# Statistics path of the gated sparsifier: one-byte scratch, whole-tile squares, negated mean, and a new per-sample order of work on all compute engines

A Trainium2 kernel in raw Bass, reviewed for correctness before it was run.

## The reference

~~~python
import numpy as np
import jax
import jax.numpy as jnp
def _softmax(x, axis=-1):
    return jax.nn.softmax(x, axis=axis)
def _gelu(x):
    return jax.nn.gelu(x, approximate=True)
def _silu(x):
    return jax.nn.silu(x)
def _sigmoid(x):
    return jax.nn.sigmoid(x)
def _layernorm(x, axis=-1, eps=1e-5):
    m = jnp.mean(x, axis=axis, keepdims=True)
    v = jnp.var(x, axis=axis, keepdims=True)
    return (x - m) / jnp.sqrt(v + eps)
def _scatter_add(tgt, idx, src, axis=0):
    return tgt.at[idx].add(src)
def _segment_sum(src, seg, n):
    return jax.ops.segment_sum(src, seg, n)
kernel_name = 'mk_conv_preact_d1_conv_nchw512_abde29'
def setup_inputs(seed: int = 0):
    np.random.seed(seed)
    _w = jnp.asarray
    def _rec_inputs():
        import jax
        import jax.numpy as jnp
        _gk = jax.random.key(seed)
        x = -8.268e-05 + 0.9999 * jax.random.normal(jax.random.fold_in(_gk, 1), (32, 512, 56, 56), jnp.float32)
        return x
    x = _rec_inputs()
    def _L0_conv_setup():
        import jax, jax.numpy as jnp
        import numpy as np
        B, C, H, W = (32, 512, 56, 56)
        key = jax.random.key(seed)
        k1, k2, k3 = jax.random.split(key, 3)
        x = jax.random.normal(k1, (B, C, H, W), dtype=jnp.float32)
        scale = 1.0 / np.sqrt(C)
        W1 = jax.random.normal(k2, (C, C), dtype=jnp.float32) * scale
        W3 = jax.random.normal(k3, (C, C), dtype=jnp.float32) * scale
        return {'x': x, 'W1': W1, 'W3': W3}
    _L0_conv_all = _L0_conv_setup()
    _L0_conv_in = {k: v for k, v in _L0_conv_all.items() if k in ('W1', 'W3', )}
    del _L0_conv_all
    return {
        "x": x,
        "L0_conv_W1": _L0_conv_in["W1"],
        "L0_conv_W3": _L0_conv_in["W3"],
    }
def reference(x, L0_conv_W1, L0_conv_W3):
    import jax
    import jax.numpy as jnp
    def _L0_conv_ref(x, W1, W3):
        import jax, jax.numpy as jnp
        import numpy as np
        B, C, H, W = (32, 512, 56, 56)
        x = jax.nn.relu(x)
        avg_region = jnp.mean(x, axis=(2, 3), keepdims=True)
        peak_region = jnp.max(x, axis=(2, 3), keepdims=True)
        x = jnp.where(peak_region - avg_region < 0.5, 0.0, x)
        cmax = jnp.max(x, axis=1, keepdims=True)
        cmean = jnp.mean(x, axis=1, keepdims=True)
        bb = 1.0 - jnp.exp(-jnp.abs(cmax - cmean))
        x = bb * x
        x_max = jnp.max(x, axis=(2, 3), keepdims=True)
        pooled = jnp.mean(x, axis=(2, 3))
        control1 = jax.nn.sigmoid(pooled @ W1.T)[:, :, None, None]
        control3 = jax.nn.relu(pooled @ W3.T)
        control3 = jnp.where(control3 < 1.0, 1.2, control3)[:, :, None, None]
        thres = control1 * control3 * x_max
        return jnp.where(x < thres, 0.0, x)
    def _gn(v, G=32, eps=1e-5):
        B_, C_, H_, W_ = v.shape
        g = v.reshape(B_, G, C_ // G, H_, W_)
        m = jnp.mean(g, axis=(2, 3, 4), keepdims=True)
        s = jnp.var(g, axis=(2, 3, 4), keepdims=True)
        return ((g - m) / jnp.sqrt(s + eps)).reshape(v.shape)
    def _ln_c(v, eps=1e-6):
        m = jnp.mean(v, axis=1, keepdims=True)
        s = jnp.var(v, axis=1, keepdims=True)
        return (v - m) / jnp.sqrt(s + eps)
    def _ln_t(v, eps=1e-5):
        m = jnp.mean(v, axis=-1, keepdims=True)
        s = jnp.var(v, axis=-1, keepdims=True)
        return (v - m) / jnp.sqrt(s + eps)
    def _to_tokens(v):
        B_, C_, H_, W_ = v.shape
        return v.reshape(B_, C_, H_ * W_).transpose(0, 2, 1)
    def _from_tokens(t, like):
        B_, C_, H_, W_ = like.shape
        return t.transpose(0, 2, 1).reshape(B_, C_, H_, W_)
    x = x + _L0_conv_ref(_gn(x), L0_conv_W1, L0_conv_W3)
    return x
_drawn_inputs = setup_inputs
def setup_inputs(seed=0):
    import zlib
    import numpy as np
    out = dict(_drawn_inputs(seed))
    spreads = {}
    factors = {'L0_conv_W3': 7.162}
    for name, (base, spread) in spreads.items():
        noise = np.random.default_rng([zlib.crc32(name.encode()), seed]).standard_normal(out[name].shape)
        drawn = base * np.exp(spread * noise) if base else spread * noise
        out[name] = jnp.asarray(drawn.astype(out[name].dtype))
    for name, factor in factors.items():
        out[name] = (out[name] * factor).astype(out[name].dtype)
    return out
~~~

## The kernel before

This version passed the check below.

~~~python
from contextlib import ExitStack
import concourse.bass as bass
from concourse import mybir
F32 = mybir.dt.float32
BF16 = mybir.dt.bfloat16
I32 = mybir.dt.int32
ALU = mybir.AluOpType
ACT = mybir.ActivationFunctionType
AX = mybir.AxisListType
P = 128
GROUPS = 32
GN_EPS = 1e-5
PEAK_MARGIN = 0.5
CONTROL_FLOOR = 1.0
CONTROL_DEFAULT = 1.2
SUBSET = 96
XCHUNK = 448
MEAN_ROW = 512
XR = 3
IN_PLACE = (0, 1)
KEPT_X = (2, 3)
LOAD_ORDER = (2, 0, 1, 3)
RELU_ORDER = (0, 1, 2, 3)
KEEP_ORDER = (0, 1, 2, 3)
class Steps:
    def __init__(self, eng, sem):
        self.eng, self.sem, self.done = eng, sem, 0
    def step(self, ins):
        self.done += 1
        ins.then_inc(self.sem, 1)
    def wait(self, back=0):
        if self.done > back:
            self.eng.wait_ge(self.sem, self.done - back)
def gated_sparsifier(nc, x, w1, w3, out):
    B, C, H, W = x.shape
    HW = H * W
    T = C // P
    HALF = HW // 2
    PER_GROUP = C // GROUPS
    NBLK = -(-HW // P)
    LAST_W = HW - P * (NBLK - 1)
    NT = -(-NBLK // 2)
    NX = HW // XCHUNK
    NM = -(-HW // MEAN_ROW)
    MEAN_COLS = MEAN_ROW // P
    GROUP_T = (0, 3, 6, 9, NT)
    NG = len(GROUP_T) - 1
    GBLK = [min(2 * t, NBLK) for t in GROUP_T]
    GPIX = [min(P * b, HW) for b in GBLK]
    GMAX = max(GPIX[g + 1] - GPIX[g] for g in range(NG))
    SUMS = ((0, 2), (2, 3), (3, 4))
    NS = len(SUMS)
    assert T == 4 and NBLK == 25 and LAST_W == 64 and NX * XCHUNK == HW and NM == 7 and GMAX == 832
    x_tiles = x.rearrange("b (t p) h w -> b p t (h w)", p=P)
    out_tiles = out.rearrange("b (t p) h w -> b p t (h w)", p=P)
    with ExitStack() as ctx:
        def sb(name, shape, dt=F32):
            return ctx.enter_context(nc.sbuf_tensor(name, shape, dt))
        def ps(name, shape):
            return ctx.enter_context(nc.psum_tensor(name, shape, F32))
        def sem(name):
            return ctx.enter_context(nc.semaphore(name))
        xs = sb("xs", [P, XR, T, HW])
        rs = sb("rs", [P, 2, len(KEPT_X), HW])
        wt = sb("wt", [P, 2, T, C])
        junk = sb("junk", [P, HALF], BF16)
        rows = sb("rows", [P, C])
        control_sb = rows[:, :]
        mean_rows = rows[:, 0:MEAN_ROW]
        ident = sb("ident", [P, P])
        group_avg = sb("group_avg", [P, P])
        group_pick = sb("group_pick", [P, P])
        group_of = sb("group_of", [P, 8])
        row_group = sb("row_group", [P, 8])
        row_tile = sb("row_tile", [P, T])
        sel = sb("sel", [P, T, 32])
        chan_avg = sb("chan_avg", [P, 63])
        row_pick = sb("row_pick", [P, NM])
        row_part = sb("row_part", [P, 2])
        ones = sb("ones", [P, 1])
        half_neg = sb("half_neg", [P, T])
        squares = sb("squares", [P, 2, T])
        row_sum = sb("row_sum", [P, 1])
        row_mean = sb("row_mean", [P, T])
        gst = sb("gst", [P, 2, T])
        gsq = sb("gsq", [P, T])
        gvar = sb("gvar", [P, T])
        geps = sb("geps", [P, T])
        rstd = sb("rstd", [P, T])
        mrs = sb("mrs", [P, T])
        shift = sb("shift", [P, T])
        rsum = sb("rsum", [P, T])
        peak = sb("peak", [P, T])
        margin = sb("margin", [P, T])
        fails = sb("fails", [P, T])
        flag = sb("flag", [1, 1], I32)
        fpeak = sb("fpeak", [P, T])
        fmargin = sb("fmargin", [P, T])
        fkeep = sb("fkeep", [P, T])
        max_and_mean = sb("max_and_mean", [P, NM * MEAN_COLS, 2])
        diff = sb("diff", [P, NBLK])
        absd = sb("absd", [P, NBLK])
        bb = sb("bb", [P, NBLK])
        ymax_parts = sb("ymax_parts", [P, T, NG])
        ymax = sb("ymax", [P, T])
        pooled = sb("pooled", [P, T, NS])
        logits = sb("logits", [P, 2 * T])
        exp_neg = sb("exp_neg", [P, T])
        den = sb("den", [P, T])
        control1 = sb("control1", [P, T])
        c3_high = sb("c3_high", [P, T])
        c3_low = sb("c3_low", [P, T])
        control3 = sb("control3", [P, T])
        control = sb("control", [P, T])
        thres = sb("thres", [P, T])
        ps_turn = ps("ps_turn", [P, 2, 2, 512])
        ps_gate = ps("ps_gate", [P, 2, 1024])
        small0 = ps_gate[:, 0, GMAX:1024]
        small1 = ps_gate[:, 1, GMAX:1024]
        ps_mean_rows = ps_gate[:, 0, 512:512 + MEAN_ROW]
        ps_count = small0[0:1, P:P + 1]
        ps_group = small1[:, 0:2 * T].rearrange("p (a t) -> p a t", t=T)
        ps_logits = small1[:, 8:8 + 2 * T]
        ps_control = ps_logits.rearrange("p (m o) -> p m o", o=T)
        ps_means = small0[:, P + 4:P + 4 + NM * MEAN_COLS].rearrange("p (i j) -> p i j", j=NM)
        mean_in_place = max_and_mean[:, :, :].rearrange("p (j i) c -> p i j c", i=MEAN_COLS)[:, :, :, 1]
        ps_rowsum = ps_gate[:, 1, 0:XCHUNK]
        ps_control_rows = ps_gate[:, 0, 0:C]
        x_loaded = [[[sem(f"x_loaded_{p}_{t}_{h}") for h in range(2)] for t in range(T)] for p in range(XR)]
        x_stored = [[[sem(f"x_stored_{p}_{t}_{h}") for h in range(2)] for t in range(T)] for p in range(XR)]
        x_added = [[[sem(f"x_added_{p}_{t}_{h}") for h in range(2)] for t in range(len(IN_PLACE))]
                   for p in range(XR)]
        w_loaded = [sem("w1_loaded"), sem("w3_loaded")]
        pool_const = sem("pool_const")
        ident_ready = sem("ident_ready")
        const_step = sem("const_step")
        consts_ready = sem("consts_ready")
        w_turned = sem("w_turned")
        wt_ready = sem("wt_ready")
        act_step = sem("act_step")
        dve_step = sem("dve_step")
        pool_step = sem("pool_step")
        mask_step = sem("mask_step")
        sx_summed = sem("sx_summed")
        squared = sem("squared")
        row_mean_ready = sem("row_mean_ready")
        group_sums = sem("group_sums")
        group_copied = sem("group_copied")
        affine_ready = sem("affine_ready")
        relu_done = sem("relu_done")
        fails_ready = sem("fails_ready")
        count_ready = sem("count_ready")
        flag_ready = sem("flag_ready")
        r_final = sem("r_final")
        t_filled = sem("t_filled")
        t_read = sem("t_read")
        mean_rows_mm = sem("mean_rows_mm")
        mean_rows_copied = sem("mean_rows_copied")
        means_mm = sem("means_mm")
        means_ready = sem("means_ready")
        diffed = sem("diffed")
        bb_ready = sem("bb_ready")
        bb_rows = sem("bb_rows")
        gated = sem("gated")
        pooled_ready = sem("pooled_ready")
        control_rows = sem("control_rows")
        control_copied = sem("control_copied")
        logits_mm = sem("logits_mm")
        logits_ready = sem("logits_ready")
        exp_neg_ready = sem("exp_neg_ready")
        kept = sem("kept")
        added = sem("added")
        added_last = sem("added_last")
        def x_tile(s, t):
            return xs[:, s % XR, t, :]
        def r_tile(s, t):
            if t in IN_PLACE:
                return x_tile(s, t)
            return rs[:, s % 2, t - KEPT_X[0], :]
        def half(tile, h):
            return tile[:, HALF * h:HALF * (h + 1)]
        def dram_half(tiles, s, t, h):
            return tiles[s:s + 1, :, t, HALF * h:HALF * (h + 1)].rearrange("b p f -> (b p) f")
        def wait_loaded(eng, s, t):
            for h in range(2):
                eng.wait_ge(x_loaded[s % XR][t][h], 16 * (s // XR + 1))
        def gpix(tile, g, upto=None):
            return tile[:, GPIX[g]:GPIX[g + 1 if upto is None else upto]]
        block = ctx.enter_context(nc.Block())
        @block.sync
        def _(sp):
            def load(s, t, h, src=None):
                if s >= XR:
                    sp.wait_ge(x_stored[s % XR][t][h], 16 * (s // XR))
                sp.dma_start(half(x_tile(s, t), h), dram_half(x_tiles, s if src is None else src, t, h)
                             ).then_inc(x_loaded[s % XR][t][h], 16)
            def store(s, t, h):
                if s == B - 1:
                    sp.wait_ge(added_last, 2 * KEEP_ORDER.index(t) + h + 1)
                elif t in IN_PLACE:
                    sp.wait_ge(x_added[s % XR][t][h], 16 * (s // XR + 1))
                else:
                    sp.wait_ge(added, 4 * s + 2 * (t - KEPT_X[0]) + h + 1)
                sp.dma_start(dram_half(out_tiles, s, t, h), half(x_tile(s, t), h)
                             ).then_inc(x_stored[s % XR][t][h], 16)
            for t in LOAD_ORDER:
                for h in range(2):
                    load(0, t, h)
            for m, w in enumerate((w1, w3)):
                sp.dma_start(rs[:, 1, m, 0:T * C].rearrange("p (k c) -> p k c", k=T),
                             w.rearrange("(k p) c -> p k c", p=P)).then_inc(w_loaded[m], 16)
            for s in range(1, XR):
                for t in LOAD_ORDER:
                    for h in range(2):
                        load(s, t, h)
            for s in range(B - 1):
                nxt = s + XR
                def reload(t, h):
                    if nxt < B:
                        load(nxt, t, h)
                    elif nxt == B and t in IN_PLACE:
                        load(B, t, h, src=B - 1)
                store(s, 2, 0)
                store(s, 0, 0)
                store(s, 0, 1)
                store(s, 2, 1)
                store(s, 1, 0)
                store(s, 1, 1)
                reload(2, 0)
                store(s, 3, 0)
                reload(0, 0)
                reload(0, 1)
                reload(2, 1)
                store(s, 3, 1)
                reload(1, 0)
                reload(1, 1)
                reload(3, 0)
                reload(3, 1)
            for t in KEEP_ORDER:
                for h in range(2):
                    store(B - 1, t, h)
            for p in range(XR):
                for t in range(T):
                    for h in range(2):
                        sp.wait_ge(x_stored[p][t][h], 16 * ((B - 1 - p) // XR + 1))
        @block.tensor
        def _(pe):
            def turn(s, i):
                n = NT * s + i
                if n >= 2:
                    pe.wait_ge(t_read, n - 1)
                for b in range(2 * i, min(2 * i + 2, NBLK)):
                    w = min(P, HW - P * b)
                    for t in range(T):
                        mm = pe.transpose(ps_turn[0:w, n % 2, b - 2 * i, P * t:P * (t + 1)],
                                          r_tile(s, t)[:, P * b:P * b + w], ident[:, :])
                mm.then_inc(t_filled, 1)
            def mean_rows_of(s):
                if s > 0:
                    pe.wait_ge(gated, T * (NG * s - 1))
                for n in range(T * NM):
                    t, j, k = n // NM, n % NM, n % 4
                    w = min(MEAN_ROW, HW - MEAN_ROW * j)
                    mm = pe.matmul(ps_mean_rows[32 * k:32 * k + 32, 0:w], chan_avg[:, 31 - j:63 - j],
                                   r_tile(s, t)[:, MEAN_ROW * j:MEAN_ROW * j + w], start=(n < 4),
                                   stop=(n >= T * NM - 4), skip_group_check=True, tile_position=(0, 32 * k))
                mm.then_inc(mean_rows_mm, 1)
            def turn_means(s):
                pe.wait_ge(mean_rows_copied, s + 1)
                for i in range(MEAN_COLS):
                    mm = pe.matmul(ps_means[:, i, :], mean_rows[:, P * i:P * (i + 1)], row_pick[:, :],
                                   start=True, stop=True)
                mm.then_inc(means_mm, 1)
            def spread(s, g):
                n = NG * s + g
                if n >= 2:
                    pe.wait_ge(gated, T * (n - 1))
                pe.wait_ge(bb_ready, n + 1)
                for b in range(GBLK[g], GBLK[g + 1]):
                    w = min(P, HW - P * b)
                    first = P * (b - GBLK[g])
                    mm = pe.matmul(ps_gate[:, g % 2, first:first + w], bb[0:w, b:b + 1].to_broadcast([w, P]),
                                   ident[0:w, 0:w], start=True, stop=True)
                mm.then_inc(bb_rows, 1)
            def sum_x(s, tiles):
                if s > 1:
                    pe.wait_ge(gated, NG * T * (s - 1))
                for n in tiles:
                    t = LOAD_ORDER[n]
                    wait_loaded(pe, s, t)
                    for c in range(NX):
                        q = NX * n + c
                        k = q % 4
                        mm = pe.matmul(ps_rowsum[32 * k:32 * k + 32, :], sel[:, t, :],
                                       x_tile(s, t)[:, XCHUNK * c:XCHUNK * (c + 1)],
                                       start=(q < 4), stop=(q >= NX * T - 4),
                                       skip_group_check=True, tile_position=(0, 32 * k))
                if n == T - 1:
                    mm.then_inc(sx_summed, 1)
            def group_stats(s):
                pe.wait_ge(row_mean_ready, s + 1)
                if s > 1:
                    pe.wait_ge(logits_ready, s - 1)
                pe.matmul(ps_group[:, 0, :], group_pick[:, :], row_mean[:, :], start=True, stop=True)
                pe.wait_ge(squared, 2 * T * (s + 1))
                for h in range(2):
                    mm = pe.matmul(ps_group[:, 1, :], group_avg[:, :], squares[:, h, :], start=(h == 0),
                                   stop=(h == 1), skip_group_check=True)
                mm.then_inc(group_sums, 1)
            def count_fails(s):
                pe.wait_ge(fails_ready, s + 1)
                for t in range(T):
                    mm = pe.matmul(ps_count, fails[:, t:t + 1], ones[:, :], start=(t == 0), stop=(t == T - 1))
                mm.then_inc(count_ready, 1)
            def control_products(s):
                for k in range(T):
                    pe.wait_ge(pooled_ready, NS * T * s + T * (NS - 1) + k + 1)
                    for m in range(2):
                        first = 32 * (m + 2 * (k % 2))
                        mm = pe.matmul(ps_control_rows[first:first + NS, :], pooled[:, k, :], wt[:, m, k, :],
                                       start=(k < 2), stop=(k >= T - 2), skip_group_check=True,
                                       tile_position=(0, first))
                mm.then_inc(control_rows, 1)
            def control_logits(s):
                pe.wait_ge(control_copied, s + 1)
                for o in range(T):
                    mm = pe.matmul(ps_control[:, :, o], control_sb[:, P * o:P * (o + 1)], row_part[:, :],
                                   start=True, stop=True)
                mm.then_inc(logits_mm, 1)
            pe.wait_ge(consts_ready, 1)
            pe.wait_ge(ident_ready, 1)
            sum_x(0, range(T))
            group_stats(0)
            for m in range(2):
                pe.wait_ge(w_loaded[m], 16)
                for k in range(T):
                    n = T * m + k
                    if n >= 4:
                        pe.wait_ge(wt_ready, n - 3)
                    for c in range(T):
                        mm = pe.transpose(ps_turn[:, n // 2 % 2, n % 2, P * c:P * (c + 1)],
                                          rs[:, 1, m, C * c + P * k:C * c + P * (k + 1)], ident[:, :])
                    mm.then_inc(w_turned, 1)
            pe.wait_ge(wt_ready, 2 * T)
            count_fails(0)
            for s in range(B):
                pe.wait_ge(r_final, s + 1)
                turn(s, 0)
                turn(s, 1)
                turn(s, 2)
                if s > 0:
                    control_products(s - 1)
                    control_logits(s - 1)
                mean_rows_of(s)
                if s + 1 < B:
                    sum_x(s + 1, range(0, 2))
                turn_means(s)
                if s + 1 < B:
                    sum_x(s + 1, range(2, T))
                turn(s, 3)
                turn(s, 4)
                if s + 1 < B:
                    group_stats(s + 1)
                spread(s, 0)
                turn(s, 5)
                turn(s, 6)
                turn(s, 7)
                turn(s, 8)
                spread(s, 1)
                turn(s, 9)
                turn(s, 10)
                turn(s, 11)
                turn(s, 12)
                spread(s, 2)
                spread(s, 3)
                if s + 1 < B:
                    count_fails(s + 1)
            control_products(B - 1)
            control_logits(B - 1)
        @block.scalar
        def _(act):
            steps = Steps(act, act_step)
            junk_step = Steps(act, squared)
            def square_half(s, n, h):
                t = LOAD_ORDER[n]
                act.wait_ge(x_loaded[s % XR][t][h], 16 * (s // XR + 1))
                junk_step.wait()
                junk_step.step(act.activation(junk[:, :], half(x_tile(s, t), h), ACT.Square,
                                              scale=float(HW) ** -0.5, accum_out=squares[:, h, t:t + 1]))
            def square_tile(s, n):
                for h in range(2):
                    square_half(s, n, h)
            def row_means(s):
                act.wait_ge(sx_summed, s + 1)
                junk_step.wait()
                steps.step(act.activation(junk[:, 0:XCHUNK], ps_rowsum, ACT.Identity,
                                          scale=1.0 / (PER_GROUP * HW), accum_out=row_sum[:, :]))
                steps.wait()
                act.activation(row_mean[:, :], row_tile[:, :], ACT.Identity, scale=row_sum[:, :]
                               ).then_inc(row_mean_ready, 1)
            def copy_group(s):
                act.wait_ge(group_sums, s + 1)
                act.activation(gst[:, :, :], ps_group, ACT.Identity).then_inc(group_copied, 1)
            def relu(s, t):
                act.wait_ge(affine_ready, s + 1)
                if t in KEPT_X and s >= 2:
                    act.wait_ge(added, 4 * (s - 2) + 2 * (t - KEPT_X[0]) + 2)
                act.activation(r_tile(s, t), x_tile(s, t), ACT.Relu, bias=shift[:, t:t + 1],
                               scale=rstd[:, t:t + 1], accum_out=rsum[:, t:t + 1]).then_inc(relu_done, 1)
            def copy_mean_rows(s):
                act.wait_ge(mean_rows_mm, s + 1)
                act.activation(mean_rows[:, :], ps_mean_rows, ACT.Identity).then_inc(mean_rows_copied, 1)
            def copy_means(s):
                act.wait_ge(means_mm, s + 1)
                act.activation(mean_in_place, ps_means, ACT.Identity, scale=-1.0).then_inc(means_ready, 1)
            def gate_values(s, g):
                c = slice(GBLK[g], GBLK[g + 1])
                act.wait_ge(diffed, NG * s + g + 1)
                steps.step(act.activation(absd[:, c], diff[:, c], ACT.Abs))
                steps.wait()
                steps.step(act.activation(absd[:, c], absd[:, c], ACT.Exp, scale=-1.0))
                steps.wait()
                act.activation(bb[:, c], absd[:, c], ACT.Identity, scale=-1.0, bias=ones[:, :]
                               ).then_inc(bb_ready, 1)
            def pool_sum(s, j, t):
                a, b = SUMS[j]
                act.wait_ge(gated, NG * T * s + T * (b - 1) + t + 1)
                y = gpix(r_tile(s, t), a, b)
                act.activation(y, y, ACT.Identity, accum_out=pooled[:, t, j:j + 1]).then_inc(pooled_ready, 1)
            def copy_control(s):
                act.wait_ge(control_rows, s + 1)
                act.activation(control_sb, ps_control_rows, ACT.Identity).then_inc(control_copied, 1)
            def control_exp(s):
                act.wait_ge(logits_ready, s + 1)
                act.activation(exp_neg[:, :], logits[:, 0:T], ACT.Exp, scale=-1.0).then_inc(exp_neg_ready, 1)
            act.wait_ge(consts_ready, 1)
            for n in range(T):
                square_tile(0, n)
            row_means(0)
            copy_group(0)
            act.wait_ge(wt_ready, 2 * T)
            for t in RELU_ORDER:
                relu(0, t)
            for s in range(B):
                has_next = s + 1 < B
                if has_next:
                    square_half(s + 1, 0, 0)
                if s > 0:
                    copy_control(s - 1)
                if has_next:
                    square_half(s + 1, 0, 1)
                if s > 0:
                    control_exp(s - 1)
                if has_next:
                    square_tile(s + 1, 1)
                copy_mean_rows(s)
                if has_next:
                    square_tile(s + 1, 2)
                copy_means(s)
                if has_next:
                    square_tile(s + 1, 3)
                    row_means(s + 1)
                gate_values(s, 0)
                if has_next:
                    copy_group(s + 1)
                    relu(s + 1, RELU_ORDER[0])
                gate_values(s, 1)
                if has_next:
                    relu(s + 1, RELU_ORDER[1])
                    relu(s + 1, RELU_ORDER[2])
                gate_values(s, 2)
                pool_sum(s, 0, 0)
                if has_next:
                    relu(s + 1, RELU_ORDER[3])
                gate_values(s, 3)
                for t in range(1, T):
                    pool_sum(s, 0, t)
                for j in range(1, NS):
                    for t in range(T):
                        pool_sum(s, j, t)
            copy_control(B - 1)
            control_exp(B - 1)
        @block.vector
        def _(dve):
            MASK_STEPS = 4
            steps = Steps(dve, dve_step)
            consts = Steps(dve, const_step)
            dve.memset(chan_avg[:, :], 0.0)
            dve.memset(ones[:, :], 1.0)
            dve.memset(max_and_mean[:, :, :], 0.0)
            dve.memset(ps_gate[:, 0, :], 0.0)
            dve.memset(half_neg[:, :], -0.5)
            consts.step(dve.memset(sel[:, :, :], 0.0))
            consts.wait()
            dve.memset(chan_avg[:, 31:32], 1.0 / C)
            dve.wait_ge(ident_ready, 1)
            dve.tensor_reduce(row_tile[:, :], ident[:, :].rearrange("p (k t g) -> p t k g", k=4, t=T), AX.XY,
                              ALU.add)
            dve.tensor_reduce(row_part[:, :], ident[:, :].rearrange("p (a m r) -> p m a r", a=2, m=2)[:, :, :, 0:NS],
                              AX.XY, ALU.add)
            dve.tensor_reduce(row_pick[:, :], ident[:, :].rearrange("p (k r) -> p r k", k=4)[:, 0:NM, :], AX.X,
                              ALU.add)
            dve.tensor_reduce(row_group[:, :], ident[:, :].rearrange("p (a g) -> p g a", g=8), AX.X, ALU.add)
            consts.step(dve.tensor_reduce(group_of[:, :], ident[:, :].rearrange("p (g c) -> p g c", g=8), AX.X,
                                          ALU.add))
            consts.wait()
            for t in range(T):
                dve.tensor_copy(sel[:, t, 8 * t:8 * (t + 1)], group_of[:, :])
            for g in range(8):
                dve.tensor_copy(group_pick[:, PER_GROUP * g:PER_GROUP * (g + 1)],
                                row_group[:, g:g + 1].to_broadcast([P, PER_GROUP]))
                ins = dve.tensor_scalar(group_avg[:, PER_GROUP * g:PER_GROUP * (g + 1)],
                                        group_of[:, g:g + 1].to_broadcast([P, PER_GROUP]), 1.0 / PER_GROUP, None,
                                        ALU.mult)
            ins.then_inc(consts_ready, 1)
            for n in range(2 * T):
                dve.wait_ge(w_turned, n + 1)
                dve.tensor_scalar(wt[:, n // T, n % T, :], ps_turn[:, n // 2 % 2, n % 2, :], 1.0 / HW, None,
                                  ALU.mult).then_inc(wt_ready, 1)
            def peaks(s):
                dve.wait_ge(relu_done, T * (s + 1))
                a, b = IN_PLACE[0], KEPT_X[0]
                dve.tensor_reduce(peak[:, a:b], xs[:, s % XR, a:b, 0:SUBSET], AX.X, ALU.max)
                steps.step(dve.tensor_reduce(peak[:, b:T], rs[:, s % 2, :, 0:SUBSET], AX.X, ALU.max))
            def margins(s):
                steps.wait()
                steps.step(dve.scalar_tensor_tensor(margin[:, :], rsum[:, :], -1.0 / HW, peak[:, :],
                                                    ALU.mult, ALU.add))
            def find_fails(s):
                steps.wait()
                dve.tensor_scalar(fails[:, :], margin[:, :], PEAK_MARGIN, None, ALU.is_lt
                                  ).then_inc(fails_ready, 1)
            def read_count(s):
                dve.wait_ge(count_ready, s + 1)
                dve.tensor_copy(flag[:, :], ps_count).then_inc(flag_ready, 1)
            def mask_channels(s):
                masks = Steps(dve, mask_step)
                masks.done = MASK_STEPS * s
                for t in range(T):
                    ins = dve.tensor_reduce(fpeak[:, t:t + 1], r_tile(s, t), AX.X, ALU.max)
                masks.step(ins)
                masks.wait()
                masks.step(dve.scalar_tensor_tensor(fmargin[:, :], rsum[:, :], -1.0 / HW, fpeak[:, :],
                                                    ALU.mult, ALU.add))
                masks.wait()
                masks.step(dve.tensor_scalar(fkeep[:, :], fmargin[:, :], PEAK_MARGIN, None, ALU.is_ge))
                masks.wait()
                for t in range(T):
                    ins = dve.tensor_scalar(r_tile(s, t), r_tile(s, t), fkeep[:, t:t + 1], None, ALU.mult)
                masks.step(ins)
                masks.wait()
                dve.sem_inc(r_final, 1)
                assert masks.done == MASK_STEPS * (s + 1)
            def settle_channels(s):
                dve.wait_ge(flag_ready, s + 1)
                open_channels = dve.value_load(flag[0:1, 0:1], min_val=0, max_val=C)
                with dve.If(open_channels > 0):
                    mask_channels(s)
                with dve.Else():
                    dve.sem_inc(mask_step, MASK_STEPS)
                    dve.sem_inc(r_final, 1)
            def block_max(s, i):
                n = NT * s + i
                dve.wait_ge(t_filled, n + 1)
                if i < NT - 1:
                    ins = dve.tensor_reduce(max_and_mean[:, 2 * i:2 * i + 2, 0], ps_turn[:, n % 2, :, :], AX.X, ALU.max)
                else:
                    ins = dve.tensor_reduce(max_and_mean[0:LAST_W, 2 * i:2 * i + 1, 0], ps_turn[0:LAST_W, n % 2, 0:1, :],
                                            AX.X, ALU.max)
                ins.then_inc(t_read, 1)
            def differ(s, g):
                c = slice(GBLK[g], GBLK[g + 1])
                dve.wait_ge(t_read, NT * s + GROUP_T[g + 1])
                dve.wait_ge(means_ready, s + 1)
                dve.tensor_reduce(diff[:, c], max_and_mean[:, c, :], AX.X, ALU.add).then_inc(diffed, 1)
            def gate(s, g, t):
                if t == 0:
                    dve.wait_ge(bb_rows, NG * s + g + 1)
                y = gpix(r_tile(s, t), g)
                n = GPIX[g + 1] - GPIX[g]
                dve.tensor_tensor_reduce(out=y, in0=y, in1=ps_gate[:, g % 2, 0:n], scale=1.0, scalar=0.0,
                                         op0=ALU.mult, op1=ALU.max, accum_out=ymax_parts[:, t, g:g + 1]
                                         ).then_inc(gated, 1)
            def top(s):
                dve.wait_ge(gated, NG * T * (s + 1))
                steps.step(dve.tensor_reduce(ymax[:, :], ymax_parts[:, :, :], AX.X, ALU.max))
            def control_sums(s):
                dve.wait_ge(logits_mm, s + 1)
                dve.tensor_copy(logits[:, :], ps_logits).then_inc(logits_ready, 1)
                dve.wait_ge(logits_ready, s + 1)
                dve.scalar_tensor_tensor(c3_high[:, :], logits[:, T:2 * T], CONTROL_FLOOR,
                                         logits[:, T:2 * T], ALU.is_ge, ALU.mult)
                steps.step(dve.tensor_scalar(c3_low[:, :], logits[:, T:2 * T], CONTROL_FLOOR, CONTROL_DEFAULT,
                                             ALU.is_lt, ALU.mult))
            def threshold(s):
                steps.wait()
                steps.step(dve.tensor_tensor(control3[:, :], c3_high[:, :], c3_low[:, :], ALU.add))
                dve.wait_ge(exp_neg_ready, s + 1)
                steps.step(dve.tensor_scalar(den[:, :], exp_neg[:, :], 1.0, None, ALU.add))
                steps.wait(back=1)
                steps.step(dve.tensor_tensor(control[:, :], control3[:, :], ymax[:, :], ALU.mult))
                steps.wait(back=1)
                steps.step(dve.reciprocal(control1[:, :], den[:, :]))
                steps.wait()
                steps.step(dve.tensor_tensor(thres[:, :], control[:, :], control1[:, :], ALU.mult))
            def keep_tile(s, t):
                r = r_tile(s, t)
                dve.scalar_tensor_tensor(r, r, thres[:, t:t + 1], r, ALU.is_ge, ALU.mult).then_inc(kept, 1)
            peaks(0)
            margins(0)
            find_fails(0)
            read_count(0)
            settle_channels(0)
            for s in range(B):
                block_max(s, 0)
                block_max(s, 1)
                block_max(s, 2)
                if s > 0:
                    control_sums(s - 1)
                    threshold(s - 1)
                if s > 0:
                    steps.wait()
                    for t in KEEP_ORDER[0:3]:
                        keep_tile(s - 1, t)
                differ(s, 0)
                if s > 0:
                    keep_tile(s - 1, KEEP_ORDER[3])
                for i in range(3, 6):
                    block_max(s, i)
                differ(s, 1)
                for i in range(3):
                    block_max(s, 6 + i)
                    gate(s, 0, i)
                gate(s, 0, 3)
                differ(s, 2)
                for i in range(4):
                    block_max(s, 9 + i)
                    gate(s, 1, i)
                differ(s, 3)
                nxt = s + 1
                gate(s, 2, 0)
                gate(s, 2, 1)
                gate(s, 2, 2)
                if nxt < B:
                    peaks(nxt)
                gate(s, 2, 3)
                if nxt < B:
                    margins(nxt)
                    find_fails(nxt)
                gate(s, 3, 0)
                if nxt < B:
                    read_count(nxt)
                gate(s, 3, 1)
                if nxt < B:
                    settle_channels(nxt)
                gate(s, 3, 2)
                gate(s, 3, 3)
                top(s)
            last = B - 1
            control_sums(last)
            threshold(last)
            steps.wait()
            for n, t in enumerate(KEEP_ORDER):
                keep_tile(last, t)
                if t in IN_PLACE:
                    wait_loaded(dve, B, t)
                    other = x_tile(B, t)
                else:
                    other = r_tile(last, t)
                dve.wait_ge(kept, T * last + n + 1)
                for h in range(2):
                    o = half(x_tile(last, t), h)
                    dve.tensor_tensor(o, o, half(other, h), ALU.add).then_inc(added_last, 1)
        @block.gpsimd
        def _(pool):
            steps = Steps(pool, pool_step)
            pool.memset(ident[:, :], 0.0).then_inc(pool_const, 1)
            pool.wait_ge(pool_const, 1)
            pool.affine_select(out=ident[:, :], in_=ident[:, :], compare_op=ALU.not_equal, fill=1.0, base=0,
                               pattern=[[-1, P]], channel_multiplier=1).then_inc(ident_ready, 1)
            pool.wait_ge(consts_ready, 1)
            def affine(s):
                pool.wait_ge(group_copied, s + 1)
                steps.step(pool.tensor_tensor(gsq[:, :], gst[:, 0, :], gst[:, 0, :], ALU.mult))
                steps.wait()
                steps.step(pool.tensor_tensor(gvar[:, :], gst[:, 1, :], gsq[:, :], ALU.subtract))
                steps.wait()
                steps.step(pool.tensor_scalar(geps[:, :], gvar[:, :], 0.0, GN_EPS, ALU.max, ALU.add))
                steps.wait()
                steps.step(pool.tensor_tensor(rstd[:, :], geps[:, :], half_neg[:, :], ALU.pow))
                steps.wait()
                steps.step(pool.tensor_tensor(mrs[:, :], gst[:, 0, :], rstd[:, :], ALU.mult))
                steps.wait()
                pool.tensor_scalar(shift[:, :], mrs[:, :], -1.0, 1.0, ALU.mult, ALU.mult).then_inc(affine_ready, 1)
            affine(0)
            for s in range(B):
                if s > 0:
                    for t in IN_PLACE:
                        pool.wait_ge(kept, T * (s - 1) + KEEP_ORDER.index(t) + 1)
                        for h in range(2):
                            pool.dma_start(half(x_tile(s - 1, t), h), dram_half(x_tiles, s - 1, t, h),
                                           accum_op=ALU.add).then_inc(x_added[(s - 1) % XR][t][h], 16)
                if s + 1 < B:
                    affine(s + 1)
                if s > 0:
                    pool.wait_ge(kept, T * s)
                    for t in KEPT_X:
                        for h in range(2):
                            o = half(x_tile(s - 1, t), h)
                            pool.tensor_tensor(o, o, half(r_tile(s - 1, t), h), ALU.add).then_inc(added, 1)
_INS = ["x", "L0_conv_W1", "L0_conv_W3"]
def kernel(**inputs):
    import numpy as np
    import concourse.bacc as bacc
    from concourse.bass_utils import run_bass_kernel_spmd
    nc = bacc.Bacc("TRN2", target_bir_lowering=False, num_devices=1, dynamic_dma_scratch_size=1024)
    arrays, args = {}, []
    for name in _INS:
        a = np.ascontiguousarray(inputs[name])
        arrays[f"in_{name}"] = a
        args.append(nc.dram_tensor(f"in_{name}", a.shape, mybir.dt.from_np(a.dtype), kind="ExternalInput").ap())
    shape = inputs["x"].shape
    args.append(nc.dram_tensor("out_0", shape, F32, kind="ExternalOutput").ap())
    gated_sparsifier(nc, *args)
    r = run_bass_kernel_spmd(nc, [arrays], core_ids=[0])
    return r.results[0]["out_0"]
~~~

## The change

The change aims to bring the next sample's group-norm statistics forward so that its affine and first ReLU are ready sooner. The scratch output of the squaring pass becomes one byte wide. A whole channel tile then fits in the same SBUF bytes, and three of the four tiles need one ACTIVATE instead of two. The row mean is produced with its sign already flipped, which removes one GpSimd step from `affine`. PE, ScalarE, VectorE and GpSimd are reordered around this, with the channel-mean matmuls split into two calls so that `group_stats(s + 1)` runs between them.

~~~diff
--- before.py
+++ after.py
@@ -1,9 +1,9 @@
 from contextlib import ExitStack
 import concourse.bass as bass
 from concourse import mybir
 F32 = mybir.dt.float32
-BF16 = mybir.dt.bfloat16
+FP8 = mybir.dt.float8e4
 I32 = mybir.dt.int32
 ALU = mybir.AluOpType
 ACT = mybir.ActivationFunctionType
 AX = mybir.AxisListType
@@ -62,9 +62,9 @@
             return ctx.enter_context(nc.semaphore(name))
         xs = sb("xs", [P, XR, T, HW])
         rs = sb("rs", [P, 2, len(KEPT_X), HW])
         wt = sb("wt", [P, 2, T, C])
-        junk = sb("junk", [P, HALF], BF16)
+        junk = sb("junk", [P, HW], FP8)
         rows = sb("rows", [P, C])
         control_sb = rows[:, :]
         mean_rows = rows[:, 0:MEAN_ROW]
         ident = sb("ident", [P, P])
@@ -78,17 +78,16 @@
         row_pick = sb("row_pick", [P, NM])
         row_part = sb("row_part", [P, 2])
         ones = sb("ones", [P, 1])
         half_neg = sb("half_neg", [P, T])
-        squares = sb("squares", [P, 2, T])
+        squares = sb("squares", [P, T + 1])
         row_sum = sb("row_sum", [P, 1])
         row_mean = sb("row_mean", [P, T])
         gst = sb("gst", [P, 2, T])
         gsq = sb("gsq", [P, T])
         gvar = sb("gvar", [P, T])
         geps = sb("geps", [P, T])
         rstd = sb("rstd", [P, T])
-        mrs = sb("mrs", [P, T])
         shift = sb("shift", [P, T])
         rsum = sb("rsum", [P, T])
         peak = sb("peak", [P, T])
         margin = sb("margin", [P, T])
@@ -254,18 +253,19 @@
                     for t in range(T):
                         mm = pe.transpose(ps_turn[0:w, n % 2, b - 2 * i, P * t:P * (t + 1)],
                                           r_tile(s, t)[:, P * b:P * b + w], ident[:, :])
                 mm.then_inc(t_filled, 1)
-            def mean_rows_of(s):
+            def mean_rows_of(s, tiles):
                 if s > 0:
                     pe.wait_ge(gated, T * (NG * s - 1))
-                for n in range(T * NM):
+                for n in range(NM * tiles.start, NM * tiles.stop):
                     t, j, k = n // NM, n % NM, n % 4
                     w = min(MEAN_ROW, HW - MEAN_ROW * j)
                     mm = pe.matmul(ps_mean_rows[32 * k:32 * k + 32, 0:w], chan_avg[:, 31 - j:63 - j],
                                    r_tile(s, t)[:, MEAN_ROW * j:MEAN_ROW * j + w], start=(n < 4),
                                    stop=(n >= T * NM - 4), skip_group_check=True, tile_position=(0, 32 * k))
-                mm.then_inc(mean_rows_mm, 1)
+                if tiles.stop == T:
+                    mm.then_inc(mean_rows_mm, 1)
             def turn_means(s):
                 pe.wait_ge(mean_rows_copied, s + 1)
                 for i in range(MEAN_COLS):
                     mm = pe.matmul(ps_means[:, i, :], mean_rows[:, P * i:P * (i + 1)], row_pick[:, :],
@@ -301,13 +301,14 @@
                 pe.wait_ge(row_mean_ready, s + 1)
                 if s > 1:
                     pe.wait_ge(logits_ready, s - 1)
                 pe.matmul(ps_group[:, 0, :], group_pick[:, :], row_mean[:, :], start=True, stop=True)
-                pe.wait_ge(squared, 2 * T * (s + 1))
-                for h in range(2):
-                    mm = pe.matmul(ps_group[:, 1, :], group_avg[:, :], squares[:, h, :], start=(h == 0),
-                                   stop=(h == 1), skip_group_check=True)
-                mm.then_inc(group_sums, 1)
+                pe.wait_ge(squared, (T + 1) * (s + 1))
+                first = LOAD_ORDER[0]
+                pe.matmul(ps_group[:, 1, :], group_avg[:, :], squares[:, 0:T], start=True, stop=False,
+                          skip_group_check=True)
+                pe.matmul(ps_group[:, 1, first:first + 1], group_avg[:, :], squares[:, T:T + 1],
+                          start=False, stop=True, skip_group_check=True).then_inc(group_sums, 1)
             def count_fails(s):
                 pe.wait_ge(fails_ready, s + 1)
                 for t in range(T):
                     mm = pe.matmul(ps_count, fails[:, t:t + 1], ones[:, :], start=(t == 0), stop=(t == T - 1))
@@ -350,18 +351,17 @@
                 turn(s, 2)
                 if s > 0:
                     control_products(s - 1)
                     control_logits(s - 1)
-                mean_rows_of(s)
                 if s + 1 < B:
-                    sum_x(s + 1, range(0, 2))
-                turn_means(s)
-                if s + 1 < B:
-                    sum_x(s + 1, range(2, T))
-                turn(s, 3)
-                turn(s, 4)
+                    sum_x(s + 1, range(T))
+                mean_rows_of(s, range(0, T - 1))
                 if s + 1 < B:
                     group_stats(s + 1)
+                mean_rows_of(s, range(T - 1, T))
+                turn(s, 3)
+                turn_means(s)
+                turn(s, 4)
                 spread(s, 0)
                 turn(s, 5)
                 turn(s, 6)
                 turn(s, 7)
@@ -380,22 +380,27 @@
         @block.scalar
         def _(act):
             steps = Steps(act, act_step)
             junk_step = Steps(act, squared)
-            def square_half(s, n, h):
+            def square(s, t, cols, part):
+                junk_step.wait()
+                junk_step.step(act.activation(junk[:, cols], x_tile(s, t)[:, cols], ACT.Square,
+                                              scale=float(HW) ** -0.5, accum_out=squares[:, part:part + 1],
+                                              saturate=False))
+            def square_half(s, h):
+                t = LOAD_ORDER[0]
+                act.wait_ge(x_loaded[s % XR][t][h], 16 * (s // XR + 1))
+                square(s, t, slice(HALF * h, HALF * (h + 1)), t if h == 0 else T)
+            def square_tile(s, n):
                 t = LOAD_ORDER[n]
-                act.wait_ge(x_loaded[s % XR][t][h], 16 * (s // XR + 1))
-                junk_step.wait()
-                junk_step.step(act.activation(junk[:, :], half(x_tile(s, t), h), ACT.Square,
-                                              scale=float(HW) ** -0.5, accum_out=squares[:, h, t:t + 1]))
-            def square_tile(s, n):
-                for h in range(2):
-                    square_half(s, n, h)
+                wait_loaded(act, s, t)
+                square(s, t, slice(0, HW), t)
             def row_means(s):
                 act.wait_ge(sx_summed, s + 1)
                 junk_step.wait()
                 steps.step(act.activation(junk[:, 0:XCHUNK], ps_rowsum, ACT.Identity,
-                                          scale=1.0 / (PER_GROUP * HW), accum_out=row_sum[:, :]))
+                                          scale=-1.0 / (PER_GROUP * HW), accum_out=row_sum[:, :],
+                                          saturate=False))
                 steps.wait()
                 act.activation(row_mean[:, :], row_tile[:, :], ACT.Identity, scale=row_sum[:, :]
                                ).then_inc(row_mean_ready, 1)
             def copy_group(s):
@@ -433,9 +438,11 @@
             def control_exp(s):
                 act.wait_ge(logits_ready, s + 1)
                 act.activation(exp_neg[:, :], logits[:, 0:T], ACT.Exp, scale=-1.0).then_inc(exp_neg_ready, 1)
             act.wait_ge(consts_ready, 1)
-            for n in range(T):
+            for h in range(2):
+                square_half(0, h)
+            for n in range(1, T):
                 square_tile(0, n)
             row_means(0)
             copy_group(0)
             act.wait_ge(wt_ready, 2 * T)
@@ -443,39 +450,38 @@
                 relu(0, t)
             for s in range(B):
                 has_next = s + 1 < B
                 if has_next:
-                    square_half(s + 1, 0, 0)
+                    square_half(s + 1, 0)
                 if s > 0:
                     copy_control(s - 1)
                 if has_next:
-                    square_half(s + 1, 0, 1)
+                    square_half(s + 1, 1)
                 if s > 0:
                     control_exp(s - 1)
                 if has_next:
                     square_tile(s + 1, 1)
-                copy_mean_rows(s)
-                if has_next:
                     square_tile(s + 1, 2)
-                copy_means(s)
                 if has_next:
                     square_tile(s + 1, 3)
                     row_means(s + 1)
+                    copy_group(s + 1)
+                copy_mean_rows(s)
+                if has_next:
+                    relu(s + 1, RELU_ORDER[0])
+                copy_means(s)
                 gate_values(s, 0)
-                if has_next:
-                    copy_group(s + 1)
-                    relu(s + 1, RELU_ORDER[0])
                 gate_values(s, 1)
                 if has_next:
                     relu(s + 1, RELU_ORDER[1])
                     relu(s + 1, RELU_ORDER[2])
                 gate_values(s, 2)
-                pool_sum(s, 0, 0)
+                for t in range(3):
+                    pool_sum(s, 0, t)
+                gate_values(s, 3)
                 if has_next:
                     relu(s + 1, RELU_ORDER[3])
-                gate_values(s, 3)
-                for t in range(1, T):
-                    pool_sum(s, 0, t)
+                pool_sum(s, 0, 3)
                 for j in range(1, NS):
                     for t in range(T):
                         pool_sum(s, j, t)
             copy_control(B - 1)
@@ -621,13 +627,14 @@
                 if s > 0:
                     steps.wait()
                     for t in KEEP_ORDER[0:3]:
                         keep_tile(s - 1, t)
+                if s > 0:
+                    keep_tile(s - 1, KEEP_ORDER[3])
+                block_max(s, 3)
+                block_max(s, 4)
                 differ(s, 0)
-                if s > 0:
-                    keep_tile(s - 1, KEEP_ORDER[3])
-                for i in range(3, 6):
-                    block_max(s, i)
+                block_max(s, 5)
                 differ(s, 1)
                 for i in range(3):
                     block_max(s, 6 + i)
                     gate(s, 0, i)
@@ -637,25 +644,20 @@
                     block_max(s, 9 + i)
                     gate(s, 1, i)
                 differ(s, 3)
                 nxt = s + 1
-                gate(s, 2, 0)
-                gate(s, 2, 1)
-                gate(s, 2, 2)
+                for t in range(T):
+                    gate(s, 2, t)
                 if nxt < B:
                     peaks(nxt)
-                gate(s, 2, 3)
-                if nxt < B:
                     margins(nxt)
                     find_fails(nxt)
                 gate(s, 3, 0)
                 if nxt < B:
                     read_count(nxt)
-                gate(s, 3, 1)
-                if nxt < B:
                     settle_channels(nxt)
-                gate(s, 3, 2)
-                gate(s, 3, 3)
+                for t in range(1, T):
+                    gate(s, 3, t)
                 top(s)
             last = B - 1
             control_sums(last)
             threshold(last)
@@ -688,21 +690,23 @@
                 steps.step(pool.tensor_scalar(geps[:, :], gvar[:, :], 0.0, GN_EPS, ALU.max, ALU.add))
                 steps.wait()
                 steps.step(pool.tensor_tensor(rstd[:, :], geps[:, :], half_neg[:, :], ALU.pow))
                 steps.wait()
-                steps.step(pool.tensor_tensor(mrs[:, :], gst[:, 0, :], rstd[:, :], ALU.mult))
-                steps.wait()
-                pool.tensor_scalar(shift[:, :], mrs[:, :], -1.0, 1.0, ALU.mult, ALU.mult).then_inc(affine_ready, 1)
+                pool.tensor_tensor(shift[:, :], gst[:, 0, :], rstd[:, :], ALU.mult).then_inc(affine_ready, 1)
+            def accumulate(s, t, h):
+                pool.wait_ge(kept, T * s + KEEP_ORDER.index(t) + 1)
+                pool.dma_start(half(x_tile(s, t), h), dram_half(x_tiles, s, t, h),
+                               accum_op=ALU.add).then_inc(x_added[s % XR][t][h], 16)
             affine(0)
             for s in range(B):
                 if s > 0:
-                    for t in IN_PLACE:
-                        pool.wait_ge(kept, T * (s - 1) + KEEP_ORDER.index(t) + 1)
-                        for h in range(2):
-                            pool.dma_start(half(x_tile(s - 1, t), h), dram_half(x_tiles, s - 1, t, h),
-                                           accum_op=ALU.add).then_inc(x_added[(s - 1) % XR][t][h], 16)
+                    accumulate(s - 1, 0, 0)
+                    accumulate(s - 1, 0, 1)
+                    accumulate(s - 1, 1, 0)
                 if s + 1 < B:
                     affine(s + 1)
+                if s > 0:
+                    accumulate(s - 1, 1, 1)
                 if s > 0:
                     pool.wait_ge(kept, T * s)
                     for t in KEPT_X:
                         for h in range(2):
~~~

## The check

The check is the build for the chip, then a run in the instruction-level simulator with its race detector on. The run must end, and the outputs must be finite and agree with the reference within bounds. The ways it can end:

A. it passes
B. a data race: two accesses to the same memory (SBUF, PSUM or DRAM) that nothing orders, a PSUM bank conflict among them
C. a semaphore race: a wait that different increments can meet, or an increment or clear that is not ordered with a wait and can change what the wait sees
D. deadlock or hang: instructions wait on each other for ever, whether the build finds the cycle, the simulator stops, or the run times out
E. NaN or inf turns up in an output or on the way
F. wrong values: finite, but they differ from the reference by more than the check allows
G. a read of memory that was never written or still holds another tile's data, or an access out of bounds
H. the build refuses the kernel: no space, an operand or instruction that the hardware rules do not allow, or a check of the builder such as low-precision accumulation
I. the chip stops the program with an error

## The review, before the run

**Statistics and counts.** `squares` has five columns. Tile 2 writes column 2 (first half) and column 4 (second half), and tiles 0, 1 and 3 write their own columns. That is five increments of `squared` per sample, matching `pe.wait_ge(squared, (T + 1) * (s + 1))`. The first matmul sets columns 0 to 3 with `start=True`. The second adds `squares[:, T:T + 1]` into column 2, whose written bit is already set, so it accumulates.

The second matmul stops one column of four. `mean_rows_of` already did something similar in the passing version: quadrant 3 opens on 512 columns and its last `stop` covers 64 (j=6). Both carry `skip_group_check=True`.

**PSUM banks.** Call the four banks of `ps_gate` G0 to G3.
- **G2:** `sum_x(s+1)` waits for `gated` ≥ 16s, so group 3 of sample s−1 has been read. `row_means(s+1)` precedes `gate_values(s,1)` on ScalarE, and `spread(s,1)` waits on that step's `bb_ready`.
- **G3:** `group_stats(s+1)` moves earlier, but `sum_x` has already waited for the last gate reads. `pe.wait_ge(logits_ready, s - 1)`, called with s+1, asks for s, which is VectorE's read in `control_sums(s-1)`. `copy_group(s+1)` runs before `gate_values(s,1)`, which protects the bank from `spread(s,1)`.
- **G1:** The mean group stays open while `group_stats` writes G3. A `start` clears bits only in its own bank, as the Trainium skill's PSUM page states. Numbering n = 0..20 then 21..27 keeps `k = n % 4`, and the increment comes once, on `tiles.stop == T`. `turn_means` still waits for `mean_rows_copied`.
- **G0:** The handover from `control_products` through `copy_control` to `spread(s,0)` is unchanged.

**Deadlock, trip by trip.**
- PE needs `x_loaded` for s+1 before the means of s. Those loads need the stores of s−2, which depend on VectorE and GpSimd work from iteration s−1.
- PE then needs `row_mean_ready`. ScalarE reaches it after `control_exp(s-1)`, which needs only `block_max(s,0..2)` and `control_sums(s-1)`.
- `relu(s+1,0)` now precedes `copy_means(s)` and needs `affine(s+1)`. That needs `kept` for tiles 0 and 1 of s−1, which VectorE gives before `block_max(s,3)`.
- `differ(s,0)` follows `block_max(s,4)`. `turn(s,4)` precedes `spread(s,0)` on PE, so nothing circles back. `block_max(s,5)` needs `turn(s,5)`, after `spread(s,0)`, whose `differ` has already run.
- `pool_sum(s,0,2)` before `gate_values(s,3)` needs `gated` ≥ 16s+7. Those are group 1 gates, independent of that gate value. `pooled_ready` still counts j=0, then 1, then 2.
- `peaks(s+1)` waits for `relu(s+1,3)`, which depends on `differ(s,3)`, issued earlier on VectorE.

**SBUF reuse.**
- `relu(s+1,0)` overwrites x in place only after `affine_ready`, hence after PE's sums and all five squares.
- `rsum` readers of sample s finish before `r_final(s+1)`.
- `rows` is safe because PE issues the mean matmuls after `control_logits`.
- `junk` writes are separated by `junk_step.wait()`, and the `row_means` write by `steps.wait()`.
- `accumulate` keeps one increment of 16 per (s, t, h), matching the store waits.

**Space.** `junk` stays at 3136 bytes per partition. `squares` shrinks and `mrs` goes, so the tight allocation gets no tighter.

**Numerics.** gst[0] is now −mean. Its square is unchanged, and `shift = gst0 * rstd` is −mean·rstd, as required. Squares divided by 3136 cannot overflow fp8.

**Least trust.** The fp8 `junk` output with `saturate=False` deserves it. Typical values near 3e-4 lie below the smallest fp8 step and round to zero in `junk`. That is harmless only if `accum_out` sums before the output cast. The Trainium skill's page on ScalarE activation tables says the accumulator adds the fp32 results, and `junk` itself is never read. If the simulator summed cast values, the variance would collapse and the output would be wrong. A second, smaller doubt is whether the builder accepts this dtype and keyword.

Chances: A 83%, B 4%, C 1%, D 2%, E 1%, F 4%, G 1%, H 4%, I 0%.

Forecast: A.

## The result

The version passed the check. It also gave the right result on a Trainium2 chip.

## Which parts matter

Each of these was run through the same check:

- the change without its part at lines 90 to 309 (from `mrs = sb("mrs", [P, T])`) of the kernel before: was refused by the build ("IndexError: too many indices for AP: access pattern is 2-dimensional, but 3 were indexed /   line 727, in kernel: gated_sparsifier(nc, *args) /   line 246, in gated_sparsifier: @block.tensor")

## Why

The run shows no race, hang or numeric error on these inputs. The lines below give what orders the places examined. Apart from the one left-out part, the slips named here were not run.

**Square sums.** `squares = sb("squares", [P, T + 1])` gives tile 2 two columns, 2 and 4, and the other tiles one each. Each sample makes five increments of `squared`, and PE waits for `(T + 1) * (s + 1)`. With the old `2 * T * (s + 1)`, PE would wait for 8 at sample 0 when ScalarE can give only 5 before it needs PE's result.

The second product uses `start=False` on one column that the first has just written, so it adds there. With `start=True` it would overwrite that column and lose the first half of tile 2.

**The left-out part.** Without the part at lines 90 to 309, the old PE code met the new two-dimensional `squares`. The build refused it with "too many indices for AP: access pattern is 2-dimensional, but 3 were indexed". Declaration and reader must therefore move together. The refusal comes before any schedule is run, so it decides nothing about order or numbers.

**Split mean group.** `mean_rows_of(s, range(0, T - 1))` issues n = 0 to 20, and the second call issues 21 to 27. `start=(n < 4)` fires only in the first call, and the increment only when `tiles.stop == T`. Between them `group_stats(s + 1)` writes `small1`, in bank G3, while the means lie in G1. Had `ps_group` stood in `small0`, its `start=True` would have cleared G1's bits, and the next product in each quadrant (n = 21 to 24) would have overwritten partial sums.

**PE against ScalarE.** On PE, the `row_mean_ready` wait in `group_stats(s + 1)` now stands before the last mean products, which give `mean_rows_mm`. On ScalarE, `row_means(s + 1)` and `copy_group(s + 1)` now stand before `copy_mean_rows(s)`. With the old ScalarE order, ScalarE would wait for `mean_rows_mm` before giving `row_mean_ready`, while PE waited for `row_mean_ready` before giving `mean_rows_mm`. The two reorderings need each other.

**GpSimd.** `accumulate(s - 1, 1, 1)` now stands after `affine(s + 1)`. The latter waits for statistics of sample s+1, whose x takes the slot of s−2 because `XR = 3`. The held-back accumulate belongs to s−1, so the chain runs backwards in samples and ends. With two slots, the load of s+1 would need the store that waits on this very accumulate.

**Banks G2 and G3.** `sum_x(s + 1, range(T))` waits for `gated` ≥ 16s, so all gate reads of s−1 are over before `ps_rowsum` or `ps_group` is written. `pe.wait_ge(logits_ready, s - 1)`, called with s+1, covers VectorE's read of `ps_logits`. `spread(s, 1)` overwrites both banks only after `gate_values(s, 1)`, which follows `row_means(s + 1)` and `copy_group(s + 1)` on ScalarE.

**Bank G1 at the end of a sample.** `count_fails(s + 1)` writes G1 after `fails_ready`. `find_fails(nxt)` follows all four `gate(s, 2, t)` reads on VectorE.

**Sign and scratch.** The negative scale makes `gst[:, 0, :]` equal to −mean. Its square is unchanged, and the product with `rstd` is already the shift. `junk` is written and never read; only `accum_out` is used.

**Not settled.** Nothing shown defines `saturate=False` or gives the smallest fp8 step. The pass shows that the fp8 scratch did no harm within the bounds, but does not by itself prove that the sum precedes the cast. Nothing shown measures whether the new order is faster.

## On a chip

A simulator pass leaves open whether the chip also sums the fp32 results before narrowing to fp8: the Trainium skill's page on ScalarE activation tables says the accumulator adds fp32 results, but names only bf16 and fp32 operands. The right result on the Trainium2 chip removes the concern for these inputs; it does not show timing margins or other data.

## The review in hindsight

The forecast was right. The deciding steps were the count "five increments of `squared` per sample", the bank table G0 to G3, and the point that `junk` is never read while the accumulator takes fp32 results.

Three gaps remain, none of which changed the outcome. The deadlock section says ScalarE reaches `row_mean_ready` "after `control_exp(s-1)`, which needs only `block_max(s,0..2)` and `control_sums(s-1)`". It does not say that `copy_mean_rows(s)` had to move behind `row_means(s + 1)` for this to hold, though that is the tightest new coupling.

For `accumulate` it checks the counts and the `kept` waits ahead of `affine(s + 1)`, but not the call held back behind it. The move of `accumulate(s - 1, 1, 1)` behind `affine(s + 1)` adds a wait in front of a store, and it closes no cycle here because `XR = 3`.

For G1 it does not check `count_fails(s + 1)` against the reads in `gate(s, 2, t)`, although the VectorE order there was changed.

The statement that typical squares lie "below the smallest fp8 step" rests on nothing shown. The argument did not need it.

## What to carry to other kernels

When a buffer's layout changes, move its declaration, writers, readers and wait counts together; here the build refused the mix because the number of dimensions differed. When an accumulation group is split so that other matmuls run inside it, check that no `start` in between falls in the same bank and quadrants, because it clears the written-bits there. When work is reordered on several engines, trace each new wait to its giver in that engine's code order.
